# A change to a kernel

A Trainium2 kernel in Tile for eight cores. Each change is traced through the code before it is run; then its result is given, and at the end why.

## The inputs

From the reference program:

~~~python
kernel_name = 'mk_adaln_d1_jaxref_r4_969ac7'
_drawn_inputs = setup_float32
def setup_float32(seed: int=0):
    np.random.seed(seed)
    _w = jnp.asarray
    def _L0_attn_setup():
        import jax, jax.numpy as jnp
        import numpy as np
        HIDDEN = 512
        NUM_HEADS = 16
        HEAD_DIM = HIDDEN // NUM_HEADS
        RANK = 64
        BATCH = 1
        SEQ = 512
        key = jax.random.key(0)
        k1, k2, k3, k4, k5 = jax.random.split(key, 5)
        s_in = 0.02
        return {'hidden_states': jax.random.normal(k1, (BATCH, SEQ, HIDDEN), jnp.float32), 'Wq': jax.random.normal(k2, (RANK, HIDDEN), jnp.float32) * s_in, 'Wk': jax.random.normal(k3, (RANK, HIDDEN), jnp.float32) * s_in, 'Wv': jax.random.normal(k4, (HIDDEN, HIDDEN), jnp.float32) * s_in, 'Wo': jax.random.normal(k5, (HIDDEN, HIDDEN), jnp.float32) * s_in}
    _L0_attn_in = _L0_attn_setup()
    def _L0_ffn_setup():
        import math
        import jax, jax.numpy as jnp
        import numpy as np
        DIM = 512
        RANK = 8
        B, T = (4, 1024)
        def _orthogonal(key, n):
            a = jax.random.normal(key, (n, n), dtype=jnp.float32)
            q, r = jnp.linalg.qr(a)
            q = q * jnp.sign(jnp.diagonal(r))[None, :]
            return q
        key = jax.random.key(0)
        kx, kf = jax.random.split(key)
        x = jax.random.normal(kx, (B, T, DIM), dtype=jnp.float32)
        fkeys = jax.random.split(kf, RANK)
        factors = jnp.stack([_orthogonal(fkeys[r], DIM) * (r + 1) ** (-0.5) for r in range(RANK)])
        bias = jnp.zeros((DIM,), dtype=jnp.float32)
        return {'x': x, 'factors': factors, 'bias': bias}
    _L0_ffn_in = _L0_ffn_setup()
    _L0_c = _w((lambda *s: np.random.randn(*s).astype(np.float32) * 0.05)(4, 512))
    _L0_wmod = _w((lambda *s: np.random.randn(*s).astype(np.float32) * 0.05)(512, 6 * 512) * 512 ** (-0.5))
    _d = {'L0_attn_hidden_states': _L0_attn_in['hidden_states'], 'L0_attn_Wq': _L0_attn_in['Wq'], 'L0_attn_Wk': _L0_attn_in['Wk'], 'L0_attn_Wv': _L0_attn_in['Wv'], 'L0_attn_Wo': _L0_attn_in['Wo'], 'L0_ffn_factors': _L0_ffn_in['factors'], 'L0_ffn_bias': _L0_ffn_in['bias'], 'L0_c': _L0_c, 'L0_wmod': _L0_wmod}
    _x0 = _d['L0_attn_hidden_states']
    _d['L0_attn_hidden_states'] = jax.random.normal(jax.random.fold_in(jax.random.key(0), 1), (4, 1024, 512), dtype=_x0.dtype)
    del _x0
    return _d
def setup_float32(seed=0):
    import zlib
    import numpy as np
    out = dict(_drawn_inputs(seed))
    spreads = {'L0_ffn_bias': (0.0, 0.877)}
    factors = {'L0_attn_Wq': 7.96, 'L0_attn_Wk': 7.449, 'L0_attn_Wv': 7.243, 'L0_attn_Wo': 7.234}
    for name, (base, spread) in spreads.items():
        noise = np.random.default_rng([zlib.crc32(name.encode()), seed]).standard_normal(out[name].shape)
        drawn = base * np.exp(spread * noise) if base else spread * noise
        out[name] = jnp.asarray(drawn.astype(out[name].dtype))
    for name, factor in factors.items():
        out[name] = (out[name] * factor).astype(out[name].dtype)
    return out
def setup_inputs():
    return {k: jnp.asarray(v).astype(jnp.bfloat16) for k, v in setup_float32(0).items()}
~~~

## The kernel

This version passes the check below.

~~~python
from concourse import bass, mybir
from concourse.libnrt import (
    PhysicalAddress,
    get_dma_mask_from_physical,
    logical_to_physical_core_id,
)
from concourse.kernels.custom_comms.operand import DstId, remote_transfer
from concourse.masks import make_identity
F32 = mybir.dt.float32
BF16 = mybir.dt.bfloat16
F16 = mybir.dt.float16
ALU = mybir.AluOpType
ACTF = mybir.ActivationFunctionType
ET = mybir.EngineType
AX = mybir.AxisListType
P = 128
D = 512
EPS = 1e-5
MAX_SCALE = 64.0
def input_shard_spec():
    cores = ("core_a", "core_b", "hbm")
    return {
        "L0_attn_hidden_states": (("core_a", "core_b"), "hbm", None),
        "L0_attn_Wo": (("core_b", "hbm"), None),
        "L0_ffn_factors": (None, ("core_b", "hbm"), None),
        "L0_wmod": (None, cores),
    }
class Route:
    def __init__(self, arm):
        self.arm = arm
        self.rank = arm.logical % 8
        self.first = arm.logical - self.rank
    def phys(self, rank):
        return logical_to_physical_core_id(self.first + rank, self.arm.node_id_4)
    def mask(self, rank):
        return get_dma_mask_from_physical(self.arm.pa.phys, self.phys(rank))
    def mask_between(self, src, dst):
        return get_dma_mask_from_physical(self.phys(src), self.phys(dst))
    def dst(self, rank):
        pa = PhysicalAddress.from_phys(self.phys(rank))
        return DstId(rid=pa.rid, pnc=pa.pnc)
    def die_masks(self):
        first = self.rank - self.rank % 4
        taken, res = 0, {}
        for k in sorted(
            range(first, first + 4), key=lambda k: (bin(self.mask(k)).count("1"), k)
        ):
            free = self.mask(k) & ~taken
            mine = [e for e in range(16) if free >> e & 1][:4]
            assert len(mine) == 4
            res[k] = sum(1 << e for e in mine)
            taken |= res[k]
        return res
def arms(tc, engines):
    for arm in tc.SwitchCoreId(engines, n=256):
        yield Route(arm)
def kernel(tc, ins, outs):
    nc = tc.nc
    with (
        tc.sbuf_pool(name="const", bufs=1) as cp,
        tc.sbuf_pool(name="work", bufs=2) as wp,
        tc.psum_pool(name="ps", bufs=1) as pp,
        tc.manual_schedule(
            engines={ET.PE, ET.Activation, ET.DVE, ET.Pool, ET.SP}
        ),
    ):
        build(tc, nc, ins, outs[0], cp, wp, pp)
def build(tc, nc, ins, out, cp, wp, pp):
    def ps(tag, shape, dt, name):
        return pp.tile(shape, dt, name=name, tag=tag)
    def sb(shape, dt, name):
        return cp.tile(shape, dt, name=name)
    c_sb = sb([4, D], BF16, "c_sb")
    x_sb = sb([P, 4, D], BF16, "x_sb")
    wm_sb = sb([P, 4, 384], BF16, "wm_sb")
    wqk_sb = sb([P, D], BF16, "wqk_sb")
    wo_sb = sb([P, D], BF16, "wo_sb")
    wv_sb = sb([P, 4, D], BF16, "wv_sb")
    f_sb = sb([P, 8, D], BF16, "f_sb")
    bias_sb = sb([P, D], BF16, "bias_sb")
    x_in = ins["L0_attn_hidden_states"]
    nc.scalar.dma_start(out=c_sb[:], in_=ins["L0_c"][:, :])
    nc.sync.dma_start(out=x_sb[:, 0, :], in_=x_in[0, 0:P, :])
    nc.sync.dma_start(
        out=wm_sb[:], in_=ins["L0_wmod"][:, :].rearrange("(t p) c -> p t c", p=P)
    )
    for t in range(1, 4):
        nc.sync.dma_start(out=x_sb[:, t, :], in_=x_in[0, t * P : (t + 1) * P, :])
    nc.sync.dma_start(out=wqk_sb[0:64, :], in_=ins["L0_attn_Wq"][:, :])
    nc.sync.dma_start(out=wqk_sb[64:128, :], in_=ins["L0_attn_Wk"][:, :])
    nc.sync.dma_start(out=wo_sb[:], in_=ins["L0_attn_Wo"][:, :])
    nc.sync.dma_start(
        out=wv_sb[:], in_=ins["L0_attn_Wv"][:, :].rearrange("(t p) d -> p t d", p=P)
    )
    id_b = sb([P, P], BF16, "id_b")
    id_h = sb([P, P], F16, "id_h")
    ones_row = sb([1, P], F16, "ones_row")
    ones_col = sb([P, 1], BF16, "ones_col")
    ones_sq = sb([P, P], BF16, "ones_sq")
    mhalf = sb([P, 4], F32, "mhalf")
    wake = sb([1, 1], F32, "wake")
    make_identity(nc, id_b[:])
    nc.vector.memset(wake[:], 0.0)
    nc.vector.memset(ones_row[:], 1.0)
    nc.vector.memset(ones_col[:], 1.0)
    nc.vector.memset(mhalf[:], -0.5)
    nc.vector.memset(ones_sq[:], 1.0)
    nc.scalar.activation(wake[:], wake[:], ACTF.Exp)
    nc.vector.tensor_copy(id_h[:], id_b[:])
    zeros = sb([P, D], BF16, "zeros")
    nc.vector.memset(zeros[:], 0.0)
    def spin(n):
        for _ in range(n):
            nc.tensor.matmul(idle_ps[:], lhsT=id_b[:], rhs=zeros[:], start=True, stop=True)
    def load_factors():
        nc.vector.memset(f_sb[0:1, :, 0:1], 0.0)
        for g in range(0, 8, 2):
            nc.sync.dma_start(
                out=f_sb[:, g : g + 2, :],
                in_=ins["L0_ffn_factors"][g : g + 2, :, :].rearrange("r d e -> d r e"),
            )
        nc.sync.dma_start(
            out=bias_sb[:], in_=ins["L0_ffn_bias"][:].unsqueeze(0).to_broadcast([P, D])
        )
    mrow = sb([1, 3072], F16, "mrow")
    grow = sb([1, 3072], BF16, "grow")
    wvo = sb([P, 4, 4, P], BF16, "wvo")
    fsum = sb([P, 4, D], BF16, "fsum")
    ka = [sb([65, D], F16, f"ka{h}") for h in range(2)]
    vp = [sb([P, 4, D], BF16, f"vp{h}") for h in range(2)]
    recv = sb([P, 8, 4, D], BF16, "recv")
    qa = sb([65, D], F16, "qa")
    for h in range(2):
        nc.vector.memset(ka[h][64:65, :], MAX_SCALE)
    idle_ps = ps("x", [P, D], F32, "idle_ps")
    shared = [mrow, grow, wvo, fsum, ka[1], vp[1], recv]
    with tc.collective(
        replica_groups=[list(range(8))], shared_outs=[s[:] for s in shared], sems=16
    ) as cc:
        s_mod, s_g, s_wvo, s_f, s_k = cc.sems[0:5]
        s_v = cc.sems[5:9]
        s_o = cc.sems[9:12]
        s_e = cc.sems[12:16]
        spin(4)
        ct_ps = ps("r", [P, 4, 4], BF16, "ct_ps")
        for t in range(4):
            nc.tensor.transpose(
                ct_ps[:, t, :], c_sb[:, t * P : (t + 1) * P], id_b[0:4, 0:4]
            )
        ce = sb([P, 4, 4], F32, "ce")
        sct = sb([P, 4, 4, 2], BF16, "sct")
        nc.scalar.activation(ce[:], ct_ps[:], ACTF.Exp, scale=-1.0)
        st = sb([P, 4, 6], F32, "st")
        ag = sb([P, 4, 2], F32, "ag")
        rstd = sb([P, 4], F32, "rstd")
        ve = sb([P, 4], F32, "ve")
        xn = sb([P, 4, D], F16, "xn")
        xt = sb([P, 4, D], F16, "xt")
        def stats(t):
            nc.vector.bn_stats(st[:, t, :], x_sb[:, t, :])
            nc.vector.bn_aggr(ag[:, t, :], st[:, t, :])
        def rsq(sl):
            nc.vector.tensor_scalar_add(ve[:, sl], ag[:, sl, 1], EPS)
            nc.gpsimd.tensor_tensor(
                out=rstd[:, sl], in0=ve[:, sl], in1=mhalf[:, sl], op=ALU.pow
            )
        def norm(t):
            nc.vector.tensor_scalar(
                out=xn[:, t, :], in0=x_sb[:, t, :], scalar1=ag[:, t, 0:1],
                scalar2=rstd[:, t : t + 1], op0=ALU.subtract, op1=ALU.mult,
            )
        def xpose(t, tag):
            tp = ps(tag, [P, 4, P], F16, f"tp{t}")
            for dt in range(4):
                nc.tensor.transpose(tp[:, dt, :], xn[:, t, dt * P : (dt + 1) * P], id_h[:])
            o = xt[:, :, t * P : (t + 1) * P]
            if t % 2:
                nc.vector.tensor_copy(o, tp[:])
            else:
                nc.scalar.copy(o, tp[:])
        stats(0)
        nc.vector.tensor_scalar_add(ce[:], ce[:], 1.0)
        nc.vector.reciprocal(ce[:], ce[:])
        for k in range(2):
            nc.vector.tensor_tensor(out=sct[:, :, :, k], in0=ct_ps[:], in1=ce[:], op=ALU.mult)
        spin(2)
        m_ps = ps("y", [8, 384], F32, "m_ps")
        for t in range(4):
            nc.tensor.matmul(
                m_ps[:], lhsT=sct[:, t, :, :].rearrange("p b k -> p (b k)"),
                rhs=wm_sb[:, t, :], start=t == 0, stop=t == 3,
            )
        spin(2)
        stats(1)
        rsq(slice(0, 2))
        mv = sb([8, 384], F16, "mv")
        mg = sb([8, 384], BF16, "mg")
        nc.scalar.copy(mv[:], m_ps[:])
        nc.scalar.copy(mg[:], m_ps[:])
        for src, dst, sem in ((mv, mrow, s_mod), (mg, grow, s_g)):
            inc = cc.remote_dma_broadcast_einops(
                dst[:], src[:], remote_sem=sem, rearrange="R S c -> S () (R c)"
            )
            cc.wait_inc(sem, inc, acquire=[dst[:]])
        stats(2)
        stats(3)
        load_factors()
        rsq(slice(2, 4))
        wqkt = sb([P, 4, P], BF16, "wqkt")
        wq_ps = ps("r", [P, 4, P], BF16, "wq_ps")
        for t in range(4):
            nc.tensor.transpose(wq_ps[:, t, :], wqk_sb[:, t * P : (t + 1) * P], id_b[:])
        nc.scalar.copy(wqkt[:], wq_ps[:])
        wot = sb([P, 4, P], BF16, "wot")
        wot_ps = ps("s", [P, 4, P], BF16, "wot_ps")
        for ft in range(4):
            nc.tensor.transpose(wot_ps[:, ft, :], wo_sb[:, ft * P : (ft + 1) * P], id_b[:])
        nc.scalar.copy(wot[:], wot_ps[:])
        norm(0)
        norm(1)
        wvo_ps = ps("y", [P, 4, P], F32, "wvo_ps")
        for dt in range(4):
            for ft in range(4):
                nc.tensor.matmul(
                    wvo_ps[:, dt, :], lhsT=wv_sb[:, ft, dt * P : (dt + 1) * P],
                    rhs=wot[:, ft, :], start=ft == 0, stop=ft == 3,
                )
        xpose(0, "t")
        norm(2)
        norm(3)
        one = ones_row[0:1, 0:1]
        mc_ps = ps("r", [P, 6, 4], F32, "mc_ps")
        for k, ch in enumerate((1, 4, 0, 3)):
            for t in range(4):
                o = ch * D + t * P
                nc.tensor.matmul(
                    mc_ps[:, k, t : t + 1], lhsT=mrow[0:1, o : o + P], rhs=one,
                    start=True, stop=True,
                )
        for k, ch in enumerate((2, 5)):
            for t in range(4):
                o = ch * D + t * P
                nc.tensor.matmul(
                    mc_ps[:, 4 + k, t : t + 1], lhsT=grow[0:1, o : o + P],
                    rhs=ones_col[0:1, :], start=True, stop=True,
                )
        xpose(1, "o")
        mcol = sb([P, 4, 4], F32, "mcol")
        msh = sb([P, 2, 4], F16, "msh")
        nc.vector.tensor_scalar_add(mcol[:, 0:2, :], mc_ps[:, 0:2, :], 1.0)
        nc.vector.tensor_copy(msh[:], mc_ps[:, 2:4, :])
        nc.vector.tensor_copy(mcol[:, 2:4, :], mc_ps[:, 2:4, :])
        gr = sb([P, 2, 4], F32, "gr")
        nc.vector.tensor_copy(gr[:], mc_ps[:, 4:6, :])
        wvo_my = sb([P, 4, P], BF16, "wvo_my")
        nc.scalar.copy(wvo_my[:], wvo_ps[:])
        def send(pairs):
            for rt in arms(tc, [ET.Pool]):
                for to, src, dst, sem in pairs:
                    if to == "die":
                        masks = rt.die_masks()
                    else:
                        masks = {rt.rank ^ 1: rt.mask(rt.rank ^ 1)}
                    cc.remote_dma_fused(
                        [
                            remote_transfer(
                                dst_ids=[rt.dst(k)], dma_engine_mask=masks[k],
                                remote_sem=sem.sem, src=src, dst=dst(rt),
                            )
                            for k in masks
                        ]
                    )
        send([("die", wvo_my[:], lambda rt: wvo[:, rt.rank % 4, :, :], s_wvo)])
        cc.wait_inc(s_wvo, 16, acquire=[wvo[:]])
        xpose(2, "x")
        xpose(3, "s")
        wqm = sb([P, 4, P], F16, "wqm")
        for t in range(4):
            if t % 2 == 0:
                nc.vector.tensor_scalar(
                    out=wqm[:, t, :], in0=wqkt[:, t, :], scalar1=mcol[:, 0, t : t + 1],
                    scalar2=None, op0=ALU.mult,
                )
            else:
                nc.scalar.mul(wqm[:, t, :], wqkt[:, t, :], mcol[:, 0, t : t + 1])
        qb_ps = ps("r", [P, 1], F32, "qb_ps")
        for t in range(4):
            nc.tensor.matmul(
                qb_ps[:], lhsT=wqkt[:, t, :], rhs=msh[:, 0, t : t + 1], start=t == 0, stop=t == 3
            )
        qb = sb([P, 1], F32, "qb")
        nc.vector.tensor_copy(qb[:], qb_ps[:])
        qk_ps = ps("y", [P, D], F32, "qk_ps")
        for dt in range(4):
            nc.tensor.matmul(
                qk_ps[:], lhsT=wqm[:, dt, :], rhs=xt[:, dt, :], start=dt == 0, stop=dt == 3
            )
        gs = sb([P, 2, 4], F32, "gs")
        gc = sb([P, 2, 4], F32, "gc")
        nc.vector.scalar_tensor_tensor(
            out=gc[:], in0=gr[:], scalar=-1.0, in1=gr[:], op0=ALU.mult, op1=ALU.max
        )
        nc.vector.tensor_scalar(
            out=gs[:], in0=gr[:], scalar1=0.0, scalar2=-0.5, op0=ALU.is_ge, op1=ALU.add
        )
        nc.vector.tensor_scalar(
            out=gc[:], in0=gc[:], scalar1=0.25, scalar2=2.0, op0=ALU.max, op1=ALU.mult
        )
        ht = sb([P, 4, D], F16, "ht")
        def mod(dt):
            nc.vector.tensor_scalar(
                out=ht[:, dt, :], in0=xt[:, dt, :], scalar1=mcol[:, 0, dt : dt + 1],
                scalar2=mcol[:, 2, dt : dt + 1], op0=ALU.mult, op1=ALU.add,
            )
        mod(0)
        nc.vector.tensor_tensor(out=gc[:], in0=gc[:], in1=gs[:], op=ALU.mult)
        g_bc = [sb([P, D], BF16, f"g_bc{k}") for k in range(2)]
        diag = [sb([P, 4, P], BF16, f"diag{k}") for k in range(2)]
        def diags(k, eng):
            for t in range(4):
                eng.tensor_scalar(
                    out=diag[k][:, t, :], in0=id_b[:], scalar1=gc[:, k, t : t + 1],
                    scalar2=None, op0=ALU.mult,
                )
        def spread(k):
            g_ps = ps("x", [P, 4, P], F32, f"g_ps{k}")
            nc.tensor.matmul(g_ps[:], lhsT=ones_sq[:], rhs=diag[k][:], start=True, stop=True)
            nc.scalar.copy(g_bc[k][:], g_ps[:].rearrange("p a b -> p (a b)"))
        nc.scalar.activation(
            ka[0][0:64, :], qk_ps[64:128, :], ACTF.Identity, bias=qb[64:128, :]
        )
        nc.vector.tensor_scalar(
            out=qa[0:64, :], in0=qk_ps[0:64, :], scalar1=qb[0:64, :], scalar2=None, op0=ALU.add
        )
        send([("peer", ka[0][0:64, :], lambda rt: ka[1][0:64, :], s_k)])
        cc.wait_inc(s_k, 16, acquire=[ka[1][0:64, :]])
        cbsb = sb([P, 4, P], F16, "cbsb")
        nc.gpsimd.tensor_scalar(
            out=cbsb[:, :, 0:64], in0=mcol[:, 1, :].unsqueeze(2).to_broadcast([P, 4, 64]),
            scalar1=1.0 / D, scalar2=None, op0=ALU.mult,
        )
        nc.gpsimd.tensor_copy(
            cbsb[:, :, 64:128], mcol[:, 3, :].unsqueeze(2).to_broadcast([P, 4, 64])
        )
        diags(0, nc.vector)
        for dt in range(1, 4):
            mod(dt)
        f_ps = ps("t", [P, D], F32, "f_ps")
        def factors(lo, hi):
            for g in range(lo, hi):
                nc.tensor.matmul(
                    f_ps[:], lhsT=id_b[:], rhs=f_sb[:, g, :], start=g == 0, stop=g == 7
                )
        def values(t):
            v_ps = ps("o" if t % 2 else "y", [P, 4, P], F32, f"v_ps{t}")
            for dt in range(4):
                nc.tensor.matmul(
                    v_ps[:], lhsT=ht[:, dt, t * P : (t + 1) * P], rhs=wvo[:, :, dt, :],
                    start=dt == 0, stop=dt == 3,
                )
            nc.vector.tensor_tensor(
                out=vp[0][:, t, :], in0=v_ps[:].rearrange("p a b -> p (a b)"), in1=g_bc[0][:],
                op=ALU.mult,
            )
        def send_values(ts):
            send(
                [
                    ("peer", vp[0][:, t, :], (lambda rt, t=t: vp[1][:, t, :]), s_v[t])
                    for t in ts
                ]
            )
            for t in ts:
                cc.wait_inc(s_v[t], 16, acquire=[vp[1][:, t, :]])
        nms, pts, o_t, r_t, x2s, x2bs, rs2s, h2s = {}, {}, {}, {}, {}, {}, {}, {}
        def scores(i):
            s_ps = ps("s", [P, 2, D], F32, f"s_ps{i}")
            for h in range(2):
                nc.tensor.matmul(
                    s_ps[:, h, :], lhsT=qa[0:64, i * P : (i + 1) * P], rhs=ka[h][0:64, :],
                    start=True, stop=True,
                )
            nm = wp.tile([P, 1], BF16, name="nm")
            nc.vector.tensor_reduce(out=nm[:], in_=s_ps[:], axis=AX.XY, op=ALU.max, negate=True)
            nms[i] = nm
        def shift(i):
            mt_ps = ps("x", [1, P], BF16, f"mt_ps{i}")
            nc.tensor.transpose(mt_ps[:], nms[i][:], id_b[:])
            nc.scalar.mul(qa[64:65, i * P : (i + 1) * P], mt_ps[:], 1.0 / MAX_SCALE)
        def probs(i):
            t_ps = ps("t", [P, 8, P], F32, f"t_ps{i}")
            for jt in range(8):
                nc.tensor.matmul(
                    t_ps[:, jt, :], lhsT=ka[jt // 4][:, (jt % 4) * P : (jt % 4 + 1) * P],
                    rhs=qa[:, i * P : (i + 1) * P], start=True, stop=True,
                )
            pt = wp.tile([P, 8, P], BF16, name="pt")
            nc.scalar.activation(pt[:], t_ps[:], ACTF.Exp)
            pts[i] = pt
        def attend(i, jts, cols=slice(0, D)):
            if i not in o_t:
                o_t[i] = ps("o", [P, D], F32, f"o_ps{i}")
                r_t[i] = ps("r", [P, 1], F32, f"r_ps{i}")
            for jt in jts:
                if cols.start == 0:
                    nc.tensor.matmul(
                        r_t[i][:], lhsT=pts[i][:, jt, :], rhs=ones_col[:],
                        start=jt == 0, stop=jt == 7,
                    )
                nc.tensor.matmul(
                    o_t[i][:, cols], lhsT=pts[i][:, jt, :], rhs=vp[jt // 4][:, jt % 4, cols],
                    start=jt == 0, stop=jt == 7,
                )
        rinvs = {}
        def resid(i, cols=slice(0, D)):
            if i not in x2s:
                rinvs[i] = wp.tile([P, 1], F32, name="rinv")
                nc.vector.reciprocal(rinvs[i][:], r_t[i][:])
                x2s[i] = wp.tile([P, D], F16, name="x2")
            nc.vector.scalar_tensor_tensor(
                out=x2s[i][:, cols], in0=o_t[i][:, cols], scalar=rinvs[i][:],
                in1=x_sb[:, i, cols], op0=ALU.mult, op1=ALU.add,
            )
        st2s = {}
        def stats2(i, parts=1):
            if i not in st2s:
                st2s[i] = wp.tile([P, 2, 6], F32, name="st2")
            ag2 = wp.tile([P, 2], F32, name="ag2")
            ve2 = wp.tile([P, 1], F32, name="ve2")
            rs2 = wp.tile([P, 1], F32, name="rs2")
            if parts == 1:
                nc.vector.bn_stats(st2s[i][:, 0, :], x2s[i][:])
            else:
                nc.vector.bn_stats(st2s[i][:, 1, :], x2s[i][:, 256:512])
            nc.vector.bn_aggr(ag2[:], st2s[i][:, 0:parts, :])
            nc.vector.tensor_scalar_add(ve2[:], ag2[:, 1:2], EPS)
            nc.gpsimd.tensor_tensor(out=rs2[:], in0=ve2[:], in1=mhalf[:, 0:1], op=ALU.pow)
            rs2s[i] = rs2
        def rest(i, cols=slice(0, D)):
            if i not in x2bs:
                x2bs[i] = wp.tile([P, D], F32, name="x2b")
            nc.gpsimd.tensor_tensor(
                out=x2bs[i][:, cols], in0=x2s[i][:, cols], in1=b1_bc[:, cols], op=ALU.add
            )
        def turn(i, dts=range(4), tag="x"):
            t2 = ps(tag, [P, 4, P], F16, f"t2_{i}_{dts[0]}")
            if i not in h2s:
                h2s[i] = wp.tile([P, 4, P], F16, name="h2")
            lo, hi = dts[0], dts[-1] + 1
            for dt in dts:
                nc.tensor.transpose(t2[:, dt, :], x2s[i][:, dt * P : (dt + 1) * P], id_h[:])
            nc.scalar.copy(h2s[i][:, lo:hi, :], t2[:, lo:hi, :])
        outr = out[:, :, :].rearrange("b (h t p) d -> (b h) t p d", h=2, t=4)
        def mix(i, y, dts, cols=slice(0, D)):
            for dt in dts:
                nc.tensor.matmul(
                    y[:, cols], lhsT=h2s[i][:, dt, :], rhs=fc[:, dt, cols],
                    start=dt == 0, stop=dt == 3,
                )
        def finish(i, y, cols=slice(0, D)):
            nc.vector.scalar_tensor_tensor(
                out=recv[:, 0, i, cols], in0=y[:, cols], scalar=rs2s[i][:],
                in1=x2bs[i][:, cols], op0=ALU.mult, op1=ALU.add,
            )
        def gather(i, cols, sems):
            for rt in arms(tc, [ET.Pool, ET.SP]):
                if rt.rank:
                    sem = sems[rt.rank // 4 % len(sems)]
                    cc.remote_dma_fused(
                        [
                            remote_transfer(
                                dst_ids=[rt.dst(0)], dma_engine_mask=rt.mask(0),
                                remote_sem=sem.sem, src=recv[:, 0, i, cols],
                                dst=recv[:, rt.rank, i, cols],
                            )
                        ]
                    )
                else:
                    step = 8 // len(sems)
                    for k, sem in enumerate(sems):
                        lo, hi = k * step, (k + 1) * step
                        n = sum(
                            bin(rt.mask_between(s, 0)).count("1")
                            for s in range(max(lo, 1), hi)
                        )
                        cc.wait_inc(sem, n, acquire=[recv[:, max(lo, 1) : hi, i, cols]])
                        nc.sync.dma_start(
                            out=outr[lo:hi, i, :, cols].rearrange("r p d -> p r d"),
                            in_=recv[:, lo:hi, i, cols],
                        )
        def ffn(i):
            y = ps("y", [P, D], F32, f"y_ps{i}")
            mix(i, y, range(4))
            finish(i, y)
            gather(i, slice(0, D), [s_o[i]])
        lo4, hi4 = range(4), range(4, 8)
        spread(0)
        factors(0, 4)
        values(0)
        scores(0)
        diags(1, nc.gpsimd)
        values(1)
        send_values([0])
        factors(4, 8)
        f_my = sb([P, D], BF16, "f_my")
        nc.scalar.mul(f_my[:], f_ps[:], 8.0 ** -0.5)
        send_values([1])
        shift(0)
        values(2)
        send([("die", f_my[:], lambda rt: fsum[:, rt.rank % 4, :], s_f)])
        cc.wait_inc(s_f, 16, acquire=[fsum[:]])
        probs(0)
        values(3)
        send_values([2, 3])
        scores(1)
        spread(1)
        attend(0, lo4)
        shift(1)
        fs = sb([P, 4, D], BF16, "fs")
        fc = sb([P, 4, D], BF16, "fc")
        cm = sb([P, D], BF16, "cm")
        bb = sb([P, D], F32, "bb")
        b1_bc = sb([P, D], F32, "b1_bc")
        cm_ps = ps("y", [P, D], F32, "cm_ps")
        for t in range(4):
            nc.tensor.matmul(
                cm_ps[:], lhsT=cbsb[:, t, :], rhs=fsum[:, t, :], start=t == 0, stop=t == 3
            )
        attend(0, hi4)
        for t in range(4):
            nc.scalar.mul(fs[:, t, :], fsum[:, t, :], mcol[:, 1, t : t + 1])
            if t == 1:
                nc.scalar.copy(cm[0:64, :], cm_ps[0:64, :])
                nc.scalar.copy(cm[64:128, :], cm_ps[0:64, :])
                nc.scalar.copy(bb[0:64, :], cm_ps[64:128, :])
                nc.scalar.copy(bb[64:128, :], cm_ps[64:128, :])
        resid(0)
        probs(1)
        scores(2)
        nc.gpsimd.tensor_tensor(out=bb[:], in0=bb[:], in1=bias_sb[:], op=ALU.add)
        nc.gpsimd.tensor_tensor(out=b1_bc[:], in0=bb[:], in1=g_bc[1][:], op=ALU.mult)
        nc.vector.tensor_tensor(
            out=fs[:], in0=fs[:], in1=cm[:].unsqueeze(1).to_broadcast([P, 4, D]),
            op=ALU.subtract,
        )
        nc.vector.tensor_tensor(
            out=fc[:], in0=fs[:], in1=g_bc[1][:].unsqueeze(1).to_broadcast([P, 4, D]),
            op=ALU.mult,
        )
        attend(1, lo4)
        turn(0)
        shift(2)
        stats2(0)
        rest(0)
        attend(1, hi4)
        probs(2)
        resid(1)
        scores(3)
        ffn(0)
        stats2(1)
        rest(1)
        attend(2, lo4)
        turn(1)
        shift(3)
        attend(2, hi4)
        resid(2)
        probs(3)
        ffn(1)
        stats2(2)
        rest(2)
        left, right = slice(0, 256), slice(256, D)
        attend(3, range(8), left)
        turn(2)
        resid(3, left)
        ffn(2)
        attend(3, range(8), right)
        rest(3, left)
        st2s[3] = wp.tile([P, 2, 6], F32, name="st2")
        nc.vector.bn_stats(st2s[3][:, 0, :], x2s[3][:, left])
        turn(3, range(0, 2))
        resid(3, right)
        stats2(3, 2)
        rest(3, right)
        y_l = ps("t", [P, 2, D], F32, "y_l")
        y_r = ps("s", [P, 2, D], F32, "y_r")
        turn(3, range(2, 4), "y")
        mix(3, y_l[:, 0, :], range(0, 2), left)
        mix(3, y_r[:, 0, :], range(0, 2), right)
        mix(3, y_l[:, 0, :], range(2, 4), left)
        mix(3, y_r[:, 0, :], range(2, 4), right)
        finish(3, y_l[:, 0, :], left)
        gather(3, left, s_e[0:2])
        finish(3, y_r[:, 0, :], right)
        gather(3, right, s_e[2:4])
~~~

## The check

Each version is built for the chip and then run in the instruction-level simulator with its race detector on. The run must end, and the outputs must be finite and agree with the reference within bounds. A version can fail by a data race, a semaphore race, a deadlock, NaN or inf, wrong values, a read of memory that it has not written, or a refusal by the build. The simulator fills memory that was never written with NaN and refuses most reads of bytes that still belong to an earlier tile. Tile gives a tile its slot at its first write; tiles of one tag take their slots in the order in which the code first writes them, while other ready work may be reordered; a deadlock over slots is found when the kernel is built.

## Change 1, to the kernel above

~~~diff
--- before.py
+++ after.py
@@ -89,9 +89,11 @@
     nc.sync.dma_start(out=wqk_sb[0:64, :], in_=ins["L0_attn_Wq"][:, :])
     nc.sync.dma_start(out=wqk_sb[64:128, :], in_=ins["L0_attn_Wk"][:, :])
     nc.sync.dma_start(out=wo_sb[:], in_=ins["L0_attn_Wo"][:, :])
-    nc.sync.dma_start(
-        out=wv_sb[:], in_=ins["L0_attn_Wv"][:, :].rearrange("(t p) d -> p t d", p=P)
-    )
+    for h in range(2):
+        nc.sync.dma_start(
+            out=wv_sb[:, :, h * 256 : (h + 1) * 256],
+            in_=ins["L0_attn_Wv"][:, h * 256 : (h + 1) * 256].rearrange("(t p) d -> p t d", p=P),
+        )
     id_b = sb([P, P], BF16, "id_b")
     id_h = sb([P, P], F16, "id_h")
     ones_row = sb([1, P], F16, "ones_row")
@@ -112,16 +114,13 @@
     def spin(n):
         for _ in range(n):
             nc.tensor.matmul(idle_ps[:], lhsT=id_b[:], rhs=zeros[:], start=True, stop=True)
-    def load_factors():
-        nc.vector.memset(f_sb[0:1, :, 0:1], 0.0)
-        for g in range(0, 8, 2):
+    def load_factors(lo, hi):
+        nc.vector.memset(f_sb[0:1, lo:hi, 0:1], 0.0)
+        for g in range(lo, hi, 2):
             nc.sync.dma_start(
                 out=f_sb[:, g : g + 2, :],
                 in_=ins["L0_ffn_factors"][g : g + 2, :, :].rearrange("r d e -> d r e"),
             )
-        nc.sync.dma_start(
-            out=bias_sb[:], in_=ins["L0_ffn_bias"][:].unsqueeze(0).to_broadcast([P, D])
-        )
     mrow = sb([1, 3072], F16, "mrow")
     grow = sb([1, 3072], BF16, "grow")
     wvo = sb([P, 4, 4, P], BF16, "wvo")
@@ -135,12 +134,11 @@
     idle_ps = ps("x", [P, D], F32, "idle_ps")
     shared = [mrow, grow, wvo, fsum, ka[1], vp[1], recv]
     with tc.collective(
-        replica_groups=[list(range(8))], shared_outs=[s[:] for s in shared], sems=16
+        replica_groups=[list(range(8))], shared_outs=[s[:] for s in shared], sems=19
     ) as cc:
         s_mod, s_g, s_wvo, s_f, s_k = cc.sems[0:5]
         s_v = cc.sems[5:9]
-        s_o = cc.sems[9:12]
-        s_e = cc.sems[12:16]
+        s_o = [cc.sems[9 + 2 * k : 11 + 2 * k] for k in range(5)]
         spin(4)
         ct_ps = ps("r", [P, 4, 4], BF16, "ct_ps")
         for t in range(4):
@@ -169,15 +167,15 @@
                 out=xn[:, t, :], in0=x_sb[:, t, :], scalar1=ag[:, t, 0:1],
                 scalar2=rstd[:, t : t + 1], op0=ALU.subtract, op1=ALU.mult,
             )
-        def xpose(t, tag):
+        def xpose(t, tag, eng):
             tp = ps(tag, [P, 4, P], F16, f"tp{t}")
             for dt in range(4):
                 nc.tensor.transpose(tp[:, dt, :], xn[:, t, dt * P : (dt + 1) * P], id_h[:])
             o = xt[:, :, t * P : (t + 1) * P]
-            if t % 2:
+            if eng is nc.scalar:
+                nc.scalar.copy(o, tp[:])
+            else:
                 nc.vector.tensor_copy(o, tp[:])
-            else:
-                nc.scalar.copy(o, tp[:])
         stats(0)
         nc.vector.tensor_scalar_add(ce[:], ce[:], 1.0)
         nc.vector.reciprocal(ce[:], ce[:])
@@ -203,55 +201,50 @@
             )
             cc.wait_inc(sem, inc, acquire=[dst[:]])
         stats(2)
+        load_factors(0, 4)
         stats(3)
-        load_factors()
         rsq(slice(2, 4))
+        wot = sb([P, 4, P], BF16, "wot")
+        wot_ps = ps("s", [P, 4, P], BF16, "wot_ps")
+        for ft in range(4):
+            nc.tensor.transpose(wot_ps[:, ft, :], wo_sb[:, ft * P : (ft + 1) * P], id_b[:])
+        nc.scalar.copy(wot[:], wot_ps[:])
         wqkt = sb([P, 4, P], BF16, "wqkt")
         wq_ps = ps("r", [P, 4, P], BF16, "wq_ps")
         for t in range(4):
             nc.tensor.transpose(wq_ps[:, t, :], wqk_sb[:, t * P : (t + 1) * P], id_b[:])
         nc.scalar.copy(wqkt[:], wq_ps[:])
-        wot = sb([P, 4, P], BF16, "wot")
-        wot_ps = ps("s", [P, 4, P], BF16, "wot_ps")
-        for ft in range(4):
-            nc.tensor.transpose(wot_ps[:, ft, :], wo_sb[:, ft * P : (ft + 1) * P], id_b[:])
-        nc.scalar.copy(wot[:], wot_ps[:])
         norm(0)
         norm(1)
         wvo_ps = ps("y", [P, 4, P], F32, "wvo_ps")
-        for dt in range(4):
-            for ft in range(4):
-                nc.tensor.matmul(
-                    wvo_ps[:, dt, :], lhsT=wv_sb[:, ft, dt * P : (dt + 1) * P],
-                    rhs=wot[:, ft, :], start=ft == 0, stop=ft == 3,
-                )
-        xpose(0, "t")
+        def fuse(dts):
+            for dt in dts:
+                for ft in range(4):
+                    nc.tensor.matmul(
+                        wvo_ps[:, dt, :], lhsT=wv_sb[:, ft, dt * P : (dt + 1) * P],
+                        rhs=wot[:, ft, :], start=ft == 0, stop=ft == 3,
+                    )
+        one = ones_row[0:1, 0:1]
+        mc_ps = ps("r", [P, 6, 4], F32, "mc_ps")
+        def columns(k, ch, row, unit):
+            for t in range(4):
+                o = ch * D + t * P
+                nc.tensor.matmul(
+                    mc_ps[:, k, t : t + 1], lhsT=row[0:1, o : o + P], rhs=unit,
+                    start=True, stop=True,
+                )
+        fuse((0, 1))
+        xpose(0, "t", nc.scalar)
+        fuse((2, 3))
         norm(2)
         norm(3)
-        one = ones_row[0:1, 0:1]
-        mc_ps = ps("r", [P, 6, 4], F32, "mc_ps")
-        for k, ch in enumerate((1, 4, 0, 3)):
-            for t in range(4):
-                o = ch * D + t * P
-                nc.tensor.matmul(
-                    mc_ps[:, k, t : t + 1], lhsT=mrow[0:1, o : o + P], rhs=one,
-                    start=True, stop=True,
-                )
-        for k, ch in enumerate((2, 5)):
-            for t in range(4):
-                o = ch * D + t * P
-                nc.tensor.matmul(
-                    mc_ps[:, 4 + k, t : t + 1], lhsT=grow[0:1, o : o + P],
-                    rhs=ones_col[0:1, :], start=True, stop=True,
-                )
-        xpose(1, "o")
+        columns(0, 1, mrow, one)
+        columns(1, 0, mrow, one)
         mcol = sb([P, 4, 4], F32, "mcol")
-        msh = sb([P, 2, 4], F16, "msh")
-        nc.vector.tensor_scalar_add(mcol[:, 0:2, :], mc_ps[:, 0:2, :], 1.0)
-        nc.vector.tensor_copy(msh[:], mc_ps[:, 2:4, :])
-        nc.vector.tensor_copy(mcol[:, 2:4, :], mc_ps[:, 2:4, :])
-        gr = sb([P, 2, 4], F32, "gr")
-        nc.vector.tensor_copy(gr[:], mc_ps[:, 4:6, :])
+        msh = sb([P, 4], F16, "msh")
+        nc.vector.tensor_scalar_add(mcol[:, 0, :], mc_ps[:, 0, :], 1.0)
+        nc.vector.tensor_copy(msh[:], mc_ps[:, 1, :])
+        nc.vector.tensor_copy(mcol[:, 1, :], mc_ps[:, 1, :])
         wvo_my = sb([P, 4, P], BF16, "wvo_my")
         nc.scalar.copy(wvo_my[:], wvo_ps[:])
         def send(pairs):
@@ -272,48 +265,61 @@
                     )
         send([("die", wvo_my[:], lambda rt: wvo[:, rt.rank % 4, :, :], s_wvo)])
         cc.wait_inc(s_wvo, 16, acquire=[wvo[:]])
-        xpose(2, "x")
-        xpose(3, "s")
+        xpose(1, "o", nc.scalar)
         wqm = sb([P, 4, P], F16, "wqm")
         for t in range(4):
-            if t % 2 == 0:
-                nc.vector.tensor_scalar(
-                    out=wqm[:, t, :], in0=wqkt[:, t, :], scalar1=mcol[:, 0, t : t + 1],
-                    scalar2=None, op0=ALU.mult,
-                )
-            else:
-                nc.scalar.mul(wqm[:, t, :], wqkt[:, t, :], mcol[:, 0, t : t + 1])
-        qb_ps = ps("r", [P, 1], F32, "qb_ps")
+            nc.vector.tensor_scalar(
+                out=wqm[:, t, :], in0=wqkt[:, t, :], scalar1=mcol[:, 0, t : t + 1],
+                scalar2=None, op0=ALU.mult,
+            )
+        xpose(2, "x", nc.vector)
+        xpose(3, "s", nc.scalar)
+        columns(2, 4, mrow, one)
+        columns(3, 3, mrow, one)
+        columns(4, 2, grow, ones_col[0:1, :])
+        columns(5, 5, grow, ones_col[0:1, :])
+        gr = sb([P, 2, 4], F32, "gr")
+        gs = sb([P, 2, 4], F32, "gs")
+        gc = sb([P, 2, 4], F32, "gc")
+        nc.vector.tensor_copy(gr[:], mc_ps[:, 4:6, :])
+        nc.vector.tensor_scalar_add(mcol[:, 2, :], mc_ps[:, 2, :], 1.0)
+        nc.vector.tensor_copy(mcol[:, 3, :], mc_ps[:, 3, :])
+        qb_ps = ps("s", [P, 1], F32, "qb_ps")
         for t in range(4):
             nc.tensor.matmul(
-                qb_ps[:], lhsT=wqkt[:, t, :], rhs=msh[:, 0, t : t + 1], start=t == 0, stop=t == 3
+                qb_ps[:], lhsT=wqkt[:, t, :], rhs=msh[:, t : t + 1], start=t == 0, stop=t == 3
             )
         qb = sb([P, 1], F32, "qb")
         nc.vector.tensor_copy(qb[:], qb_ps[:])
-        qk_ps = ps("y", [P, D], F32, "qk_ps")
-        for dt in range(4):
-            nc.tensor.matmul(
-                qk_ps[:], lhsT=wqm[:, dt, :], rhs=xt[:, dt, :], start=dt == 0, stop=dt == 3
-            )
-        gs = sb([P, 2, 4], F32, "gs")
-        gc = sb([P, 2, 4], F32, "gc")
-        nc.vector.scalar_tensor_tensor(
-            out=gc[:], in0=gr[:], scalar=-1.0, in1=gr[:], op0=ALU.mult, op1=ALU.max
-        )
-        nc.vector.tensor_scalar(
-            out=gs[:], in0=gr[:], scalar1=0.0, scalar2=-0.5, op0=ALU.is_ge, op1=ALU.add
-        )
-        nc.vector.tensor_scalar(
-            out=gc[:], in0=gc[:], scalar1=0.25, scalar2=2.0, op0=ALU.max, op1=ALU.mult
-        )
+        qk_ps = [ps(tag, [P, 256], F32, f"qk_ps{tag}") for tag in ("y", "o")]
+        for h in range(2):
+            for dt in range(4):
+                nc.tensor.matmul(
+                    qk_ps[h][:], lhsT=wqm[:, dt, :], rhs=xt[:, dt, h * 256 : (h + 1) * 256],
+                    start=dt == 0, stop=dt == 3,
+                )
         ht = sb([P, 4, D], F16, "ht")
         def mod(dt):
             nc.vector.tensor_scalar(
                 out=ht[:, dt, :], in0=xt[:, dt, :], scalar1=mcol[:, 0, dt : dt + 1],
-                scalar2=mcol[:, 2, dt : dt + 1], op0=ALU.mult, op1=ALU.add,
-            )
+                scalar2=mcol[:, 1, dt : dt + 1], op0=ALU.mult, op1=ALU.add,
+            )
+        nc.scalar.activation(
+            ht[:, 3, :], xt[:, 3, :], ACTF.Identity, bias=mcol[:, 1, 3:4], scale=mcol[:, 0, 3:4]
+        )
+        nc.vector.scalar_tensor_tensor(
+            out=gc[:], in0=gr[:], scalar=-1.0, in1=gr[:], op0=ALU.mult, op1=ALU.max
+        )
+        nc.vector.tensor_scalar(
+            out=gs[:], in0=gr[:], scalar1=0.0, scalar2=-0.5, op0=ALU.is_ge, op1=ALU.add
+        )
         mod(0)
+        nc.vector.tensor_scalar(
+            out=gc[:], in0=gc[:], scalar1=0.25, scalar2=2.0, op0=ALU.max, op1=ALU.mult
+        )
+        mod(1)
         nc.vector.tensor_tensor(out=gc[:], in0=gc[:], in1=gs[:], op=ALU.mult)
+        mod(2)
         g_bc = [sb([P, D], BF16, f"g_bc{k}") for k in range(2)]
         diag = [sb([P, 4, P], BF16, f"diag{k}") for k in range(2)]
         def diags(k, eng):
@@ -326,40 +332,51 @@
             g_ps = ps("x", [P, 4, P], F32, f"g_ps{k}")
             nc.tensor.matmul(g_ps[:], lhsT=ones_sq[:], rhs=diag[k][:], start=True, stop=True)
             nc.scalar.copy(g_bc[k][:], g_ps[:].rearrange("p a b -> p (a b)"))
-        nc.scalar.activation(
-            ka[0][0:64, :], qk_ps[64:128, :], ACTF.Identity, bias=qb[64:128, :]
-        )
-        nc.vector.tensor_scalar(
-            out=qa[0:64, :], in0=qk_ps[0:64, :], scalar1=qb[0:64, :], scalar2=None, op0=ALU.add
-        )
+        def evac_act(dst, lo, h):
+            nc.scalar.activation(
+                dst[0:64, h * 256 : (h + 1) * 256], qk_ps[h][lo : lo + 64, :], ACTF.Identity,
+                bias=qb[lo : lo + 64, :],
+            )
+        def evac_dve(dst, lo, h):
+            nc.vector.tensor_scalar(
+                out=dst[0:64, h * 256 : (h + 1) * 256], in0=qk_ps[h][lo : lo + 64, :],
+                scalar1=qb[lo : lo + 64, :], scalar2=None, op0=ALU.add,
+            )
+        evac_act(ka[0], 64, 0)
+        evac_dve(ka[0], 64, 1)
+        evac_dve(qa, 0, 0)
+        evac_act(qa, 0, 1)
         send([("peer", ka[0][0:64, :], lambda rt: ka[1][0:64, :], s_k)])
         cc.wait_inc(s_k, 16, acquire=[ka[1][0:64, :]])
+        load_factors(4, 8)
+        nc.sync.dma_start(
+            out=bias_sb[:], in_=ins["L0_ffn_bias"][:].unsqueeze(0).to_broadcast([P, D])
+        )
         cbsb = sb([P, 4, P], F16, "cbsb")
         nc.gpsimd.tensor_scalar(
-            out=cbsb[:, :, 0:64], in0=mcol[:, 1, :].unsqueeze(2).to_broadcast([P, 4, 64]),
+            out=cbsb[:, :, 0:64], in0=mcol[:, 2, :].unsqueeze(2).to_broadcast([P, 4, 64]),
             scalar1=1.0 / D, scalar2=None, op0=ALU.mult,
         )
-        nc.gpsimd.tensor_copy(
-            cbsb[:, :, 64:128], mcol[:, 3, :].unsqueeze(2).to_broadcast([P, 4, 64])
-        )
         diags(0, nc.vector)
-        for dt in range(1, 4):
-            mod(dt)
         f_ps = ps("t", [P, D], F32, "f_ps")
         def factors(lo, hi):
             for g in range(lo, hi):
                 nc.tensor.matmul(
                     f_ps[:], lhsT=id_b[:], rhs=f_sb[:, g, :], start=g == 0, stop=g == 7
                 )
-        def values(t):
-            v_ps = ps("o" if t % 2 else "y", [P, 4, P], F32, f"v_ps{t}")
+        v_t = {}
+        def project(t):
+            v_ps = v_t[t] = ps("o" if t % 2 else "y", [P, 4, P], F32, f"v_ps{t}")
             for dt in range(4):
                 nc.tensor.matmul(
                     v_ps[:], lhsT=ht[:, dt, t * P : (t + 1) * P], rhs=wvo[:, :, dt, :],
                     start=dt == 0, stop=dt == 3,
                 )
+        def values(t):
+            if t not in v_t:
+                project(t)
             nc.vector.tensor_tensor(
-                out=vp[0][:, t, :], in0=v_ps[:].rearrange("p a b -> p (a b)"), in1=g_bc[0][:],
+                out=vp[0][:, t, :], in0=v_t[t][:].rearrange("p a b -> p (a b)"), in1=g_bc[0][:],
                 op=ALU.mult,
             )
         def send_values(ts):
@@ -371,6 +388,7 @@
             )
             for t in ts:
                 cc.wait_inc(s_v[t], 16, acquire=[vp[1][:, t, :]])
+        s_t = {}
         nms, pts, o_t, r_t, x2s, x2bs, rs2s, h2s = {}, {}, {}, {}, {}, {}, {}, {}
         def scores(i):
             s_ps = ps("s", [P, 2, D], F32, f"s_ps{i}")
@@ -381,11 +399,11 @@
                 )
             nm = wp.tile([P, 1], BF16, name="nm")
             nc.vector.tensor_reduce(out=nm[:], in_=s_ps[:], axis=AX.XY, op=ALU.max, negate=True)
-            nms[i] = nm
+            nms[i], s_t[i] = nm, s_ps
         def shift(i):
-            mt_ps = ps("x", [1, P], BF16, f"mt_ps{i}")
-            nc.tensor.transpose(mt_ps[:], nms[i][:], id_b[:])
-            nc.scalar.mul(qa[64:65, i * P : (i + 1) * P], mt_ps[:], 1.0 / MAX_SCALE)
+            row = s_t[i][0:1, 0, 0:P]
+            nc.tensor.matmul(row, lhsT=nms[i][:], rhs=id_b[:], start=True, stop=True)
+            nc.scalar.mul(qa[64:65, i * P : (i + 1) * P], row, 1.0 / MAX_SCALE)
         def probs(i):
             t_ps = ps("t", [P, 8, P], F32, f"t_ps{i}")
             for jt in range(8):
@@ -399,11 +417,11 @@
         def attend(i, jts, cols=slice(0, D)):
             if i not in o_t:
                 o_t[i] = ps("o", [P, D], F32, f"o_ps{i}")
-                r_t[i] = ps("r", [P, 1], F32, f"r_ps{i}")
+                r_t[i] = ps("r", [P, 1], F32, f"r_ps{i}")[:]
             for jt in jts:
                 if cols.start == 0:
                     nc.tensor.matmul(
-                        r_t[i][:], lhsT=pts[i][:, jt, :], rhs=ones_col[:],
+                        r_t[i], lhsT=pts[i][:, jt, :], rhs=ones_col[:],
                         start=jt == 0, stop=jt == 7,
                     )
                 nc.tensor.matmul(
@@ -414,8 +432,8 @@
         def resid(i, cols=slice(0, D)):
             if i not in x2s:
                 rinvs[i] = wp.tile([P, 1], F32, name="rinv")
-                nc.vector.reciprocal(rinvs[i][:], r_t[i][:])
-                x2s[i] = wp.tile([P, D], F16, name="x2")
+                nc.vector.reciprocal(rinvs[i][:], r_t[i])
+                x2s[i] = wp.tile([P, D], F16, name="x2", bufs=3)
             nc.vector.scalar_tensor_tensor(
                 out=x2s[i][:, cols], in0=o_t[i][:, cols], scalar=rinvs[i][:],
                 in1=x_sb[:, i, cols], op0=ALU.mult, op1=ALU.add,
@@ -437,7 +455,7 @@
             rs2s[i] = rs2
         def rest(i, cols=slice(0, D)):
             if i not in x2bs:
-                x2bs[i] = wp.tile([P, D], F32, name="x2b")
+                x2bs[i] = wp.tile([P, D], F32, name="x2b", bufs=3)
             nc.gpsimd.tensor_tensor(
                 out=x2bs[i][:, cols], in0=x2s[i][:, cols], in1=b1_bc[:, cols], op=ALU.add
             )
@@ -462,25 +480,24 @@
                 in1=x2bs[i][:, cols], op0=ALU.mult, op1=ALU.add,
             )
         def gather(i, cols, sems):
-            for rt in arms(tc, [ET.Pool, ET.SP]):
+            for rt in arms(tc, [ET.Pool]):
                 if rt.rank:
-                    sem = sems[rt.rank // 4 % len(sems)]
                     cc.remote_dma_fused(
                         [
                             remote_transfer(
                                 dst_ids=[rt.dst(0)], dma_engine_mask=rt.mask(0),
-                                remote_sem=sem.sem, src=recv[:, 0, i, cols],
+                                remote_sem=sems[rt.rank // 4].sem, src=recv[:, 0, i, cols],
                                 dst=recv[:, rt.rank, i, cols],
                             )
                         ]
                     )
-                else:
-                    step = 8 // len(sems)
-                    for k, sem in enumerate(sems):
-                        lo, hi = k * step, (k + 1) * step
+        def store(pieces):
+            for rt in arms(tc, [ET.Pool, ET.SP]):
+                if rt.rank == 0:
+                    for i, cols, far, sem in pieces:
+                        lo, hi = far * 4, far * 4 + 4
                         n = sum(
-                            bin(rt.mask_between(s, 0)).count("1")
-                            for s in range(max(lo, 1), hi)
+                            bin(rt.mask_between(s, 0)).count("1") for s in range(max(lo, 1), hi)
                         )
                         cc.wait_inc(sem, n, acquire=[recv[:, max(lo, 1) : hi, i, cols]])
                         nc.sync.dma_start(
@@ -491,29 +508,35 @@
             y = ps("y", [P, D], F32, f"y_ps{i}")
             mix(i, y, range(4))
             finish(i, y)
-            gather(i, slice(0, D), [s_o[i]])
+            gather(i, full, s_o[i])
+        full, left, right = slice(0, D), slice(0, 256), slice(256, D)
         lo4, hi4 = range(4), range(4, 8)
+        factors(0, 4)
+        project(0)
         spread(0)
-        factors(0, 4)
         values(0)
         scores(0)
-        diags(1, nc.gpsimd)
         values(1)
         send_values([0])
+        values(2)
+        send_values([1])
+        shift(0)
         factors(4, 8)
         f_my = sb([P, D], BF16, "f_my")
         nc.scalar.mul(f_my[:], f_ps[:], 8.0 ** -0.5)
-        send_values([1])
-        shift(0)
-        values(2)
         send([("die", f_my[:], lambda rt: fsum[:, rt.rank % 4, :], s_f)])
         cc.wait_inc(s_f, 16, acquire=[fsum[:]])
         probs(0)
         values(3)
         send_values([2, 3])
+        nc.gpsimd.tensor_copy(
+            cbsb[:, :, 64:128], mcol[:, 3, :].unsqueeze(2).to_broadcast([P, 4, 64])
+        )
+        diags(1, nc.gpsimd)
         scores(1)
-        spread(1)
         attend(0, lo4)
+        attend(0, hi4)
+        resid(0)
         shift(1)
         fs = sb([P, 4, D], BF16, "fs")
         fc = sb([P, 4, D], BF16, "fc")
@@ -525,17 +548,15 @@
             nc.tensor.matmul(
                 cm_ps[:], lhsT=cbsb[:, t, :], rhs=fsum[:, t, :], start=t == 0, stop=t == 3
             )
-        attend(0, hi4)
         for t in range(4):
-            nc.scalar.mul(fs[:, t, :], fsum[:, t, :], mcol[:, 1, t : t + 1])
-            if t == 1:
-                nc.scalar.copy(cm[0:64, :], cm_ps[0:64, :])
-                nc.scalar.copy(cm[64:128, :], cm_ps[0:64, :])
-                nc.scalar.copy(bb[0:64, :], cm_ps[64:128, :])
-                nc.scalar.copy(bb[64:128, :], cm_ps[64:128, :])
-        resid(0)
+            nc.scalar.mul(fs[:, t, :], fsum[:, t, :], mcol[:, 2, t : t + 1])
         probs(1)
         scores(2)
+        nc.scalar.copy(cm[0:64, :], cm_ps[0:64, :])
+        nc.scalar.copy(cm[64:128, :], cm_ps[0:64, :])
+        nc.scalar.copy(bb[0:64, :], cm_ps[64:128, :])
+        nc.scalar.copy(bb[64:128, :], cm_ps[64:128, :])
+        spread(1)
         nc.gpsimd.tensor_tensor(out=bb[:], in0=bb[:], in1=bias_sb[:], op=ALU.add)
         nc.gpsimd.tensor_tensor(out=b1_bc[:], in0=bb[:], in1=g_bc[1][:], op=ALU.mult)
         nc.vector.tensor_tensor(
@@ -565,29 +586,30 @@
         resid(2)
         probs(3)
         ffn(1)
+        store([(0, full, 0, s_o[0][0]), (0, full, 1, s_o[0][1])])
         stats2(2)
         rest(2)
-        left, right = slice(0, 256), slice(256, D)
-        attend(3, range(8), left)
+        attend(3, lo4)
         turn(2)
-        resid(3, left)
+        attend(3, range(4, 6))
         ffn(2)
-        attend(3, range(8), right)
-        rest(3, left)
-        st2s[3] = wp.tile([P, 2, 6], F32, name="st2")
-        nc.vector.bn_stats(st2s[3][:, 0, :], x2s[3][:, left])
-        turn(3, range(0, 2))
-        resid(3, right)
-        stats2(3, 2)
-        rest(3, right)
+        store([(1, full, 0, s_o[1][0]), (1, full, 1, s_o[1][1])])
+        attend(3, range(6, 8))
+        resid(3)
+        rest(3)
+        stats2(3)
+        turn(3)
         y_l = ps("t", [P, 2, D], F32, "y_l")
         y_r = ps("s", [P, 2, D], F32, "y_r")
-        turn(3, range(2, 4), "y")
-        mix(3, y_l[:, 0, :], range(0, 2), left)
-        mix(3, y_r[:, 0, :], range(0, 2), right)
-        mix(3, y_l[:, 0, :], range(2, 4), left)
-        mix(3, y_r[:, 0, :], range(2, 4), right)
+        mix(3, y_l[:, 0, :], range(4), left)
+        mix(3, y_r[:, 0, :], range(4), right)
         finish(3, y_l[:, 0, :], left)
-        gather(3, left, s_e[0:2])
+        gather(3, left, s_o[3])
         finish(3, y_r[:, 0, :], right)
-        gather(3, right, s_e[2:4])
+        gather(3, right, s_o[4])
+        store(
+            [
+                (2, full, 0, s_o[2][0]), (3, left, 0, s_o[3][0]), (3, right, 0, s_o[4][0]),
+                (2, full, 1, s_o[2][1]), (3, left, 1, s_o[3][1]), (3, right, 1, s_o[4][1]),
+            ]
+        )
~~~

### Trace

1. Hunks in order.
 - `wv_sb` loads in two column halves.
 - `load_factors(lo, hi)` loses the bias DMA.
 - `sems=19`; `s_o` becomes five pairs, and `s_e` goes.
 - `xpose` takes an engine.
 - `wot` moves before `wqkt`; `fuse` and `columns` split the `wvo_ps` (tag "y") and `mc_ps` (tag "r") loops.
 - `mcol` is renumbered and `msh` is [P, 4].
 - `qb_ps` moves to tag "s"; `qk_ps` becomes two [P, 256] tiles, tags "y" and "o"; `ht[:, 3]` goes to ACT.
 - The evacuations are split in four; factors 4..7 and the bias load later.
 - `values` is split into `project` and a multiply.
 - `shift` writes into row 0 of the scores tile; `mt_ps` (tag "x") goes.
 - `x2` and `x2b` get `bufs=3`.
 - `gather` only sends, and `store` waits and writes out.
 - The main sequence is reordered and the tail simplified.

2. Loads. The halves `h * 256 : (h + 1) * 256` for h = 0, 1 cover columns 0..511 on both sides. `load_factors(0, 4)` issues g = 0, 2 and `load_factors(4, 8)` g = 4, 6, so every row of `f_sb` is written. `factors(4, 8)` comes after the second call, and `bias_sb` is loaded before the Pool add that reads it. The memsets touch only `lo:hi`, so the second leaves rows 0..3 intact.

3. Semaphores. `cc.sems[9 + 2 * k : 11 + 2 * k]` ends at 19 for k = 4, equal to `sems=19`; 0..4 and 5..8 are the others. Could two pieces meet on one semaphore? Pieces 0, 1, 2 use `s_o[0..2]`, piece 3 left `s_o[3]`, right `s_o[4]`. Ranks 1..3 hit element 0 and ranks 4..7 element 1. Far = 0 in `store` sums masks for s = 1, 2, 3; far = 1 for s = 4..7. Each semaphore has one set of senders and one wait for their whole sum.

4. Column indices. `columns(0, 1)`, `(1, 0)`, `(2, 4)`, `(3, 3)`, `(4, 2)`, `(5, 5)`. So `mcol` 0 is 1 + channel 1, 1 is channel 0, 2 is 1 + channel 4, 3 is channel 3. Readers: `wqm` uses 0; `mod` uses 0 and 1; `ht[:, 3, :]` uses scale 0 and bias 1; `cbsb` uses 2 and 3; `fs` uses 2; `msh` is channel 0. These match the old meanings. `gr` takes k = 4, 5, channels 2 and 5. `mod` runs for 0, 1, 2 and ACT writes 3, so all of `ht` is written.

5. Does the later `start=True` of `columns(2..5)` damage columns 0 and 1 of `mc_ps`? The Trainium skill's PSUM page says `first_mm` clears bits, not data, and each column is a single matmul, so nothing accumulates afterwards. DVE reads of k = 0, 1 and later PE writes share a bank, but they lie in one tile, whose same-bank accesses by two engines Tile serializes. The same reading covers `wvo_ps`: each dt group ends at ft = 3 before the next opens.

6. PSUM slots. Tags x, r, y, o take one bank each, s and t two: 8 banks. First-write orders:
 - x: idle, tp2, g_ps0, g_ps1, t2_0..t2_3.
 - r: ct, wq, mc, r_ps0..3.
 - y: m, wvo, qk y, v0, v2, cm, y0, y1, y2.
 - s: wot, tp3, qb, s0..s3, y_r.
 - o: tp1, qk o, v1, v3, o0..o3.
 - t: tp0, f_ps, t0..t3, y_l.

 Is any old tile still used after its successor's first write? mc ends at the `mcol` 3 copy, long before r_ps0. v0 is multiplied in `values(0)` before `values(2)`. f_ps is read by `f_my` before `probs(0)`. cm is copied before `ffn(0)`. v3 is multiplied before `attend(0, lo4)`. None is.

7. New `shift`. `row = s_t[i][0:1, 0, 0:P]` is overwritten by a matmul. Has the max been taken by then? The operand `nms[i]` is the output of the `tensor_reduce` over that tile, so the data dependency forces it. Is the tile still current? scores(0), shift(0), scores(1), shift(1), scores(2), shift(2), scores(3), shift(3), then `y_r`: each shift precedes the next "s" write, and that write waits for the ACT read of `row`. The value is nm.T @ identity with bf16 operands, one nonzero product per output, so it equals the transpose. Output is fp32 on partition 0, 128 columns in one bank; ACT reads PSUM and writes `qa` row 64, all four column ranges in turn. `probs(i)` follows `shift(i)` each time.

8. q and k. For h = 0 the rhs columns 0..255 need xt from tokens 0 and 1; h = 1 from 2 and 3; all four `xpose` calls come earlier. `evac_act(ka[0], 64, 0)` and `evac_dve(ka[0], 64, 1)` fill both halves of `ka[0][0:64]`; the `qa` pair fills the other. The bias slice has the same start partition as its PSUM input. DVE has one PSUM tensor and an SBUF pointer scalar, which the Vector and PSUM pages allow; its output starts at partition 0 while input starts at 64. The Vector page judges input and output quadrants separately and gives only a hold there; the hang needs two SBUF tensor inputs, absent here.

9. Cycles through engine order, early part. DVE: msh, wqm, tp2 copy, gr, mcol 2, 3, qb, gc/mod, evacuations, memset, diags(0). PE: columns 0, 1, xpose 1, 2, 3, columns 2..5, qb, qk, factors(0,4), project(0), spread(0). `spread(0)` needs diags(0), which needs `gc` from columns 4 and 5, all earlier. `project(0)` needs "y" free: its readers are evacuations h = 0, needing only qb and qk. ACT: wvo_my, xt copies, ht 3, evacuations, g_bc0. Nothing waits on a later item.

10. Middle part. `diags(1, nc.gpsimd)` follows `send_values([2, 3])`, and `spread(1)` on PE follows `probs(1)` and `scores(2)`. Could Pool wait for PE work queued behind `spread(1)`? The waits before it are s_v and s_f; they need `values(3)` and `f_my`, both earlier on every core. `cm_ps` needs the second half of `cbsb`, written after the same waits. Each exchange issues its send before its wait, in the same order on all cores, so no cross-core cycle arises.

11. Deferred store. Rank 0 may hold Pool at `store` for piece 0 before the pow of `stats2(2)`. Remote ranks' `gather(0)` depends on their own compute and on earlier exchanges that rank 0 has completed by then; their store arm is empty. The wait therefore ends. The same holds for pieces 1, 2 and 3. Do later sends disturb a store read? Each piece has its own i and columns in `recv`, and slot 0 is written by `finish` before `store` in program order. All pieces (0, 1, 2, 3 left, 3 right) times far 0 and 1 are stored, so the output is complete.

12. Tail. `attend(3)` runs jt 0..3, 4..5, 6..7: start at 0, stop at 7, with PE writing banks x and y between, not o or r. `stats2(3)` uses `parts=1` on the full 512 columns. `mix` into `y_l[:, 0, :]` and `y_r[:, 0, :]` writes left and right halves in separate tiles with dt 0..3, and `finish` reads just those halves. `turn(3)` fills all four `h2` blocks. Names `full`, `left`, `right` are set before the first `ffn`. `bufs=3` adds 3 KiB per partition at most; a per-tile `bufs` argument is a builder matter not shown.

13. Weighing. No count, index or slot order disagrees, and no engine order closes a cycle. The riskiest new access is the `shift` write into the scores tile; it is closed by `lhsT=nms[i][:]`, which depends on the reduce, and by each `shift(i)` standing before `scores(i + 1)`. Residual doubt lies in the builder's acceptance of the new argument and the nearly empty core arms. The forecast is a pass.

Verdict before the run: it passes the check (chance of passing: 86 in 100).

### Result

The version passed the check.

## Why change 1 passed

A near version read memory that it had not written, or went out of bounds:

~~~text
concourse.bass_interp.WorkerFailure: Worker process crashed during simulation: 1 (exit code 1), 2 (exit code 1), 3 (exit code 1), 4 (exit code 1), 5 (exit code 1), 6 (exit code 1), 7 (exit code 1), 8 (exit code 1)
Worker 1 raised RuntimeError: Attempt to read data for sbuf tensor g_bc0_600 (id: 53) accessed memory that's uninitialized
(The other workers' errors are in this exception's `raised`, and on stderr.)
~~~

From that version to this one:

~~~diff
--- before.py
+++ after.py
@@ -365,6 +365,7 @@
                     f_ps[:], lhsT=id_b[:], rhs=f_sb[:, g, :], start=g == 0, stop=g == 7
                 )
-        def values(t):
-            v_ps = ps("o" if t % 2 else "y", [P, 4, P], F32, f"v_ps{t}")
+        v_t = {}
+        def project(t):
+            v_ps = v_t[t] = ps("o" if t % 2 else "y", [P, 4, P], F32, f"v_ps{t}")
             for dt in range(4):
                 nc.tensor.matmul(
@@ -372,6 +373,9 @@
                     start=dt == 0, stop=dt == 3,
                 )
+        def values(t):
+            if t not in v_t:
+                project(t)
             nc.vector.tensor_tensor(
-                out=vp[0][:, t, :], in0=v_ps[:].rearrange("p a b -> p (a b)"), in1=g_bc[0][:],
+                out=vp[0][:, t, :], in0=v_t[t][:].rearrange("p a b -> p (a b)"), in1=g_bc[0][:],
                 op=ALU.mult,
             )
@@ -385,5 +389,5 @@
             for t in ts:
                 cc.wait_inc(s_v[t], 16, acquire=[vp[1][:, t, :]])
-        small = ps("r", [P, 2 * P], F32, "small")
+        s_t = {}
         nms, pts, o_t, r_t, x2s, x2bs, rs2s, h2s = {}, {}, {}, {}, {}, {}, {}, {}
         def scores(i):
@@ -396,8 +400,9 @@
             nm = wp.tile([P, 1], BF16, name="nm")
             nc.vector.tensor_reduce(out=nm[:], in_=s_ps[:], axis=AX.XY, op=ALU.max, negate=True)
-            nms[i] = nm
+            nms[i], s_t[i] = nm, s_ps
         def shift(i):
-            nc.tensor.matmul(small[0:1, P:], lhsT=nms[i][:], rhs=id_b[:], start=True, stop=True)
-            nc.scalar.mul(qa[64:65, i * P : (i + 1) * P], small[0:1, P:], 1.0 / MAX_SCALE)
+            row = s_t[i][0:1, 0, 0:P]
+            nc.tensor.matmul(row, lhsT=nms[i][:], rhs=id_b[:], start=True, stop=True)
+            nc.scalar.mul(qa[64:65, i * P : (i + 1) * P], row, 1.0 / MAX_SCALE)
         def probs(i):
             t_ps = ps("t", [P, 8, P], F32, f"t_ps{i}")
@@ -413,5 +418,5 @@
             if i not in o_t:
                 o_t[i] = ps("o", [P, D], F32, f"o_ps{i}")
-                r_t[i] = small[:, i : i + 1]
+                r_t[i] = ps("r", [P, 1], F32, f"r_ps{i}")[:]
             for jt in jts:
                 if cols.start == 0:
@@ -508,6 +513,7 @@
         lo4, hi4 = range(4), range(4, 8)
         factors(0, 4)
+        project(0)
+        spread(0)
         values(0)
-        spread(0)
         scores(0)
         values(1)
~~~

The near version broke at the gate `g_bc[0]`. It is written once, by `nc.scalar.copy(g_bc[k][:], ...)` inside `spread(0)`, and read by the multiply in `values(t)` as `in1=g_bc[0][:]`. Tile builds read-after-write edges from the order in which the code issues instructions, so a read issued before the only write gets no edge to it.

The near version issued `values(0)` first and `spread(0)` second. All eight workers stopped, and worker 1's message names `g_bc0_600` as uninitialized, which is that tile. The rule is in the message and the check's text: memory never written holds NaN, and a multiply's read of it in SBUF is refused.

This version issues `project(0)`, then `spread(0)`, then `values(0)`. Splitting `project` out keeps the projection matmuls ahead of the gate's matmul, and `if t not in v_t` stops a second projection. Because `spread(0)` now comes before `values(0)`, `v_t[0]` is multiplied only after `g_bc[0]` is written. `spread(0)` itself reads `diag[0]`, written by the earlier `diags(0, nc.vector)`.

The kernel before the change already had `spread(0)` ahead of `values(0)`; that order protected it.

On a chip. No chip run of this version is shown, and a pass in the simulator leaves that open.

The trace in hindsight. The forecast was right. No step checked `g_bc[0]` as write before read: step 9 lists "spread(0)" after "project(0)" on PE for cycles only, and step 13 names `shift` as the riskiest access. Step 10 is false in "The waits before it are s_v and s_f", taken as Pool waits: `cc.wait_inc` by default executes nothing, and later accesses of its `acquire=` buffers wait for the count. Step 11 is false in "Rank 0 may hold Pool at `store`" for the same reason: the `nc.sync.dma_start` that reads `recv` waits, not Pool. Their conclusions of no cycle survive. The pass settles the builder doubts of steps 12 and 13: `bufs=3` on a tile and the nearly empty arms were accepted.

To carry over. When a helper that computes and scales is split or its calls are reordered, check that the call writing the scale tile, here `spread(0)`, is issued before the first call that reads it, here the multiply in `values(0)`.
